# Two layers: linear attention with routed experts, gated attention with channel mixing

A Trainium2 kernel in Tile, and a series of changes to it. Each change is traced through the code, then its result is given.

Sixteen batches of 512 tokens are handled in four groups of four. `dispatch` normalises and routes a group and scatters its rows to expert slots in DRAM, `slot_tiles` runs the experts over 40 slot tiles, and `layers(g)` runs the first layer for group g beside the second layer for group g-1. All of them are Python generators: the loop over `jobs` always advances the job with the smallest time, so step counts and step sizes fix the order in which instructions and tiles are written. PSUM is split into tag `big` (three tiles of two banks) and tag `one` (two tiles of one bank), which fills the eight banks that the Trainium skill's page "PSUM — Partial Sum Buffer" gives. Tile supplies the semaphores; manual dependencies order the accumulating matmuls of `linear_attention` and the scattered rows.

## The inputs

The reference program's inputs, by name, type and shape:

~~~text
L0_attn_x: float32 [16, 512, 128]
L0_attn_Wq: float32 [128, 128]
L0_attn_Wk: float32 [128, 128]
L0_attn_Wv: float32 [128, 128]
L0_attn_Wo: float32 [128, 128]
L0_ffn_router_w: float32 [8, 128]
L0_ffn_w_fc: float32 [8, 512, 128]
L0_ffn_w_proj: float32 [8, 128, 512]
L0_ffn_shared_fc: float32 [512, 128]
L0_ffn_shared_proj: float32 [128, 512]
L1_attn_spectral_basis: float32 [2, 512, 32]
L1_attn_W_qkv: float32 [384, 128]
L1_attn_W_out: float32 [128, 128]
L1_attn_a: float32 []
L1_attn_b: float32 []
L1_attn_dt: float32 []
L1_ffn_W_r: float32 [128, 128]
L1_ffn_W_k: float32 [128, 128]
L1_ffn_W_v: float32 [128, 128]
L1_ffn_mu_r: float32 [128]
L1_ffn_mu_k: float32 [128]
~~~

## The kernel

This version passes the check below.

~~~python
from contextlib import ExitStack, nullcontext
import concourse.bass as bass
import concourse.tile as tile
from concourse import mybir
from concourse._compat import with_exitstack
F32 = mybir.dt.float32
I32 = mybir.dt.int32
U32 = mybir.dt.uint32
AF = mybir.ActivationFunctionType
ALU = mybir.AluOpType
AX = mybir.AxisListType
P = 128
B, T, D = 16, 512, 128
NT = T // P
E, FF = 8, 512
NF = FF // P
H, DH = 16, 8
NG = 4
LN_EPS = 1e-5
DEN_EPS = 1e-6
GS = 4
GT = GS * NT
QUAD = 4
SLOT_TILES = -(-((2 * GT * P + E * (P - 1)) // P) // QUAD) * QUAD
TAU = 12.5
HIDDEN = -(2.0 ** 100)
PAIR = 2 * DH
VPAD = (H - 1) * (PAIR + 2) + 32
QUERIES = ((3, (0,)), (3, (1,)), (2, (0,)), (2, (1,)), (1, (0, 1)), (0, (0, 1)))
KEYS = tuple((NT - 1 - t, parities) for t, parities in QUERIES)
_SMALL = (
    ("wqkv0", 3 * D), ("wo0", D), ("router", E), ("wqk1", 2 * NG * P), ("wv1", D), ("wo1", D),
    ("wr", D), ("wk", D), ("wv", D), ("mu_r", 1), ("mu_k", 1), ("a", 1), ("b", 1), ("dt", 1),
)
_STAYS = ("wo0", "router", "wv1", "wo1", "wr", "wk", "wv", "mu_r", "mu_k", "a", "b", "dt")
_CONST = (
    ("ident", P), ("causal", P), ("blocks", 8 * (PAIR + 2)), ("pick", 4), ("aug_q", T), ("aug_k", 2 * T), ("parity", 2),
    ("cos", NT * 4), ("sin", NT * 4), ("rank", E),
    ("upper", P), ("ones", P), ("tile", SLOT_TILES),
)
def _columns(layout):
    at, out = 0, {}
    for name, n in layout:
        out[name] = (at, at + n)
        at += n
    return out, at
_SMALL_AT, _SMALL_N = _columns(_SMALL)
_STAYS_AT, _STAYS_N = _columns([(name, n) for name, n in _SMALL if name in _STAYS])
_CONST_AT, _CONST_N = _columns(_CONST)
LAYER_STEPS = (23, 62, 44)
DISPATCH_STEPS = 11
SLOT_STEPS = 5 * SLOT_TILES // QUAD + 1
@with_exitstack
def two_layers(ctx: ExitStack, tc: tile.TileContext, x, small, const, w_fc, w_proj, out):
    nc = tc.nc
    V, S, G = nc.vector, nc.scalar, nc.gpsimd
    fixed = ctx.enter_context(tc.tile_pool(name="fixed", bufs=1))
    p2 = ctx.enter_context(tc.tile_pool(name="p2", bufs=2))
    p3 = ctx.enter_context(tc.tile_pool(name="p3", bufs=3))
    tiny = ctx.enter_context(tc.tile_pool(name="tiny", bufs=2))
    ps_big = ctx.enter_context(tc.tile_pool(name="ps_big", bufs=3, space=bass.MemoryType.PSUM))
    ps_one = ctx.enter_context(tc.tile_pool(name="ps_one", bufs=2, space=bass.MemoryType.PSUM))
    def big(name):
        return ps_big.tile([P, 2, 512], F32, tag="big", name=name)
    def one(name):
        return ps_one.tile([P, 512], F32, tag="one", name=name)
    def follows(i, first):
        tc.add_manual_dep(
            i.ins, first.ins.name,
            mybir.DependencyInfo(mybir.DependencyClass.NoSync, mybir.DependencyReason.DATA),
            reason="the first clears what the others add to",
        )
    const_sb = fixed.tile([P, _CONST_N], F32, tag="const", name="const_sb")
    small_sb = fixed.tile([P, _STAYS_N], F32, tag="small", name="small_sb")
    wfc_s = fixed.tile([P, FF], F32, tag="wfc_s", name="wfc_s")
    wpj_s = fixed.tile([P, NF, D], F32, tag="wpj_s", name="wpj_s")
    memory = ctx.enter_context(tc.tile_pool(name="memory", bufs=1, space=bass.MemoryType.DRAM))
    def load_x(b, tag, bufs):
        xs = p2.tile([P, NT, D], F32, tag=tag, name=f"{tag}_{b}", bufs=bufs)
        nc.sync.dma_start(xs, x[b].rearrange("(t p) d -> p t d", p=P))
        return xs
    passed = {
        (n, b): memory.tile([P, T], F32, tag=f"{n}{b}", name=f"{n}_{b}")
        for n in ("xnT", "x1") for b in range(B)
    }
    x_in = {b: load_x(b, "x_in", 2) for b in range(2)}
    nc.scalar.dma_start(const_sb, const)
    raw = {}
    for name in ("wqkv0", "wqk1"):
        lo, hi = _SMALL_AT[name]
        raw[name] = p3.tile([P, 1024], F32, tag="probs", name=f"raw_{name}", bufs=4)
        nc.sync.dma_start(raw[name][:, 0 : hi - lo], small[:, lo:hi])
    for names in (_STAYS[:2], _STAYS[2:]):
        (lo, _), (_, hi) = _SMALL_AT[names[0]], _SMALL_AT[names[-1]]
        (slo, _), (_, shi) = _STAYS_AT[names[0]], _STAYS_AT[names[-1]]
        nc.sync.dma_start(small_sb[:, slo:shi], small[:, lo:hi])
    nc.sync.dma_start(wfc_s, w_fc[:, E, :])
    nc.sync.dma_start(wpj_s, w_proj[:, E, :, :])
    def c_(name):
        lo, hi = _CONST_AT[name]
        return const_sb[:, lo:hi]
    def w_(name):
        lo, hi = _STAYS_AT[name]
        return small_sb[:, lo:hi]
    ident, causal = c_("ident"), c_("causal")
    blocks = c_("blocks").rearrange("p (s e) -> p s e", e=PAIR + 2)
    wqkv0 = fixed.tile([P, 3, D], F32, tag="wqkv0", name="wqkv0")
    given0 = raw["wqkv0"][:, 0 : 3 * D].rearrange("p (s u j e) -> p s u j e", s=3, u=2, j=4)
    for s in range(2):
        V.tensor_copy(
            wqkv0[:, s, :].rearrange("p (j u e) -> p u j e", u=2, j=4), given0[:, s, :, :, :]
        )
    V.tensor_copy(wqkv0[:, 2, :], raw["wqkv0"][:, 2 * D : 3 * D])
    rank = c_("rank").unsqueeze(1).to_broadcast([P, GT, E])
    cos = c_("cos").rearrange("p (t d) -> p t d", d=4)
    sin = c_("sin").rearrange("p (t d) -> p t d", d=4)
    aug_k = c_("aug_k").rearrange("p (o t) -> p o t", o=2)
    wqk1 = fixed.tile([P, 4, 4, 32], F32, tag="wqk1", name="wqk1")
    V.memset(wqk1, 0.0)
    given1 = raw["wqk1"].rearrange("p (su j o e) -> p su j o e", su=4, j=4, o=2)
    for o in range(2):
        V.tensor_copy(wqk1[:, :, :, o * DH : (o + 1) * DH], given1[:, :, :, o, 0:DH])
    omr = fixed.tile([P, 1], F32, tag="omr", name="omr")
    omk = fixed.tile([P, 1], F32, tag="omk", name="omk")
    V.tensor_scalar(omr, w_("mu_r"), -1.0, 1.0, ALU.mult, ALU.add)
    V.tensor_scalar(omk, w_("mu_k"), -1.0, 1.0, ALU.mult, ALU.add)
    alpha = fixed.tile([P, 1], F32, tag="alpha", name="alpha")
    rda = fixed.tile([P, 1], F32, tag="rda", name="rda")
    V.tensor_scalar_mul(alpha, w_("dt"), 1.0 / TAU)
    V.tensor_scalar(rda, alpha, w_("b"), 1.0, ALU.mult, ALU.add)
    V.reciprocal(rda, rda)
    V.tensor_mul(rda, rda, alpha)
    eps = fixed.tile([P, 1], F32, tag="eps", name="eps")
    V.memset(eps, LN_EPS)
    zeros = fixed.tile([P, 1, D], F32, tag="zeros", name="zeros")
    V.memset(zeros, 0.0)
    gate_bias = fixed.tile([P, 1], F32, tag="gate_bias", name="gate_bias")
    V.memset(gate_bias, -2.5)
    vpads = []
    for i in range(3):
        vp = fixed.tile([P, NT, VPAD], F32, tag=f"vpad{i}", name=f"vpad{i}")
        G.memset(vp, 0.0)
        vpads.append(vp)
    def by_head(vp):
        return vp[:, :, 0 : H * (PAIR + 2)].rearrange("p t (h e) -> p t h e", e=PAIR + 2)
    def strip(vp, t, head):
        return vp[:, t, head * (PAIR + 2) : head * (PAIR + 2) + 32]
    for vp in map(by_head, vpads):
        for o in range(2):
            G.memset(vp[:, :, o::2, PAIR + o : PAIR + o + 1], 1.0)
    vstrips = []
    for i in range(2):
        vs = fixed.tile([P, NT, 8, PAIR + 2], F32, tag=f"vstrips{i}", name=f"vstrips{i}")
        V.memset(vs, 1.0)
        vstrips.append(vs)
    states = []
    for i in range(NT - 1):
        st = fixed.tile([P, 8, 32], F32, tag=f"state{i}", name=f"state{i}")
        V.memset(st, 0.0)
        states.append(st)
    maxima = []
    for i in range(2):
        m = fixed.tile([P, NT, NG, 32], F32, tag=f"maxima{i}", name=f"maxima{i}")
        V.memset(m, 0.0)
        maxima.append(m)
    def layernorm_T(xs, xT, name):
        st = tiny.tile([P, NT, 6], F32, tag="ln_st", name=f"ln_st_{name}")
        mv = tiny.tile([P, NT, 2], F32, tag="ln_mv", name=f"ln_mv_{name}")
        for t in range(NT):
            V.bn_stats(st[:, t, :], xs[:, t, :])
            V.bn_aggr(mv[:, t, :], st[:, t, :])
        rstd = tiny.tile([P, NT], F32, tag="ln_rstd", name=f"ln_rstd_{name}")
        S.activation(rstd, mv[:, :, 1], AF.Sqrt, bias=eps, scale=1.0)
        V.reciprocal(rstd, rstd)
        xn = p2.tile([P, NT, D], F32, tag="xn", name=f"xn_{name}", bufs=GS + 1)
        for t in range(NT):
            V.tensor_scalar(
                xn[:, t, :], xs[:, t, :], mv[:, t, 0:1], rstd[:, t : t + 1], ALU.subtract, ALU.mult
            )
        pt = one(f"ln_ps_{name}")
        for t in range(NT):
            nc.tensor.transpose(pt[:, t * P : (t + 1) * P], xn[:, t, :], ident)
        S.copy(xT, pt)
        return xn
    def route(lg, g):
        def new(tag, n=E):
            return tiny.tile([P, GT, n], F32, tag=f"rt_{tag}", name=f"rt_{tag}_{g}", bufs=1)
        def kept(tag):
            return tiny.tile([P, GT, 1], F32, tag=f"rt_{tag}", name=f"rt_{tag}_{g}", bufs=2)
        def wide(a):
            return a.to_broadcast([P, GT, E])
        mx, sm, top, m1, m2 = new("mx", 1), new("sm", 1), new("top", 1), kept("m1"), kept("m2")
        pr, s1, s2, p_2 = new("pr"), new("s1"), new("s2"), new("p2")
        def row_max(o, i):
            V.tensor_reduce(o.rearrange("p t o -> p (t o)"), i, AX.X, ALU.max)
        def first(o, values, largest):
            V.tensor_tensor(o, values, wide(largest), ALU.is_equal)
            V.tensor_tensor(o, o, rank, ALU.mult)
            row_max(top, o)
            V.tensor_tensor(o, o, wide(top), ALU.is_equal)
        row_max(mx, lg)
        V.tensor_tensor(pr, lg, wide(mx), ALU.subtract)
        S.activation(pr, pr, AF.Exp)
        V.tensor_reduce(sm.rearrange("p t o -> p (t o)"), pr, AX.X, ALU.add)
        V.reciprocal(sm, sm)
        V.tensor_tensor(pr, pr, wide(sm), ALU.mult)
        row_max(m1, pr)
        first(s1, pr, m1)
        V.scalar_tensor_tensor(p_2, s1, -2.0, pr, ALU.mult, ALU.add)
        row_max(m2, p_2)
        first(s2, p_2, m2)
        V.tensor_tensor(sm, m1, m2, ALU.add)
        V.tensor_scalar_max(sm, sm, 1e-9)
        V.reciprocal(sm, sm)
        V.tensor_tensor(m1, m1, sm, ALU.mult)
        V.tensor_tensor(m2, m2, sm, ALU.mult)
        return s1, s2, m1, m2
    def places(s1, s2, g):
        def new(tag, shape, dtype=F32, bufs=1):
            return tiny.tile(shape, dtype, tag=f"pl_{tag}", name=f"pl_{tag}_{g}", bufs=bufs)
        both = new("both", [P, GT, E])
        V.tensor_tensor(both, s1, s2, ALU.add)
        pc = one(f"pl_ps_{g}")
        n = GT * E
        flat = both.rearrange("p t e -> p (t e)")
        nc.tensor.matmul(pc[:, 0:n], c_("upper"), flat, start=True, stop=True)
        nc.tensor.matmul(pc[:, n : 2 * n], c_("ones"), flat, start=True, stop=True)
        above = pc[:, 0:n].rearrange("p (t e) -> p t e", e=E)
        here = pc[:, n : 2 * n].rearrange("p (t e) -> p t e", e=E)
        sums = [new(f"sum{i}", [P, 2 * GT, E]) for i in range(2)]
        for a in sums:
            V.memset(a[:, 0:GT, :], 0.0)
        V.tensor_copy(sums[0][:, GT:, :], here)
        step, at = 1, 0
        while step < GT:
            a, o = sums[at], sums[1 - at]
            V.tensor_tensor(o[:, GT:, :], a[:, GT:, :], a[:, GT - step : 2 * GT - step, :], ALU.add)
            step, at = 2 * step, 1 - at
        upto = sums[at]
        tiles = [new(f"tiles{i}", [P, 2 * E]) for i in range(3)]
        for a in tiles:
            V.memset(a[:, 0:E], 0.0)
        own = tiles[2][:, E:]
        V.tensor_scalar(
            own, upto[:, 2 * GT - 1, :], 1.0 / P, (P / 2 - 0.5) / P, ALU.mult, ALU.add
        )
        V.tensor_scalar_add(own, own, 2.0 ** 23)
        V.tensor_scalar_add(own, own, -(2.0 ** 23))
        a, step, k = tiles[2], 1, 0
        while step < E:
            o = tiles[k]
            V.tensor_tensor(o[:, E:], a[:, E:], a[:, E - step : 2 * E - step], ALU.add)
            a, step, k = o, 2 * step, 1 - k
        ends = a[:, E:]
        base = new("base", [P, E])
        V.tensor_tensor(base, ends, own, ALU.subtract)
        V.tensor_scalar_mul(base, base, float(P))
        pos = new("pos", [P, GT, E])
        V.tensor_tensor(pos, above, upto[:, GT - 1 : 2 * GT - 1, :], ALU.add)
        V.tensor_tensor(pos, pos, base.unsqueeze(1).to_broadcast([P, GT, E]), ALU.add)
        slots = []
        for i, s in enumerate((s1, s2)):
            V.tensor_tensor(s, s, pos, ALU.mult)
            f = new("slotf", [P, GT])
            V.tensor_reduce(f, s, AX.X, ALU.add)
            slot = new(f"slot{i}", [P, GT], U32, bufs=2)
            V.tensor_copy(slot, f)
            slots.append(slot)
        ef = new("ef", [1, SLOT_TILES])
        V.memset(ef, 0.0)
        for e in range(E):
            V.scalar_tensor_tensor(
                ef, c_("tile")[0:1, :], ends[0:1, e : e + 1], ef, ALU.is_ge, ALU.add
            )
        V.tensor_scalar_min(ef, ef, E - 1.0)
        expert = new("expert", [1, SLOT_TILES], I32, bufs=2)
        V.tensor_copy(expert, ef)
        return slots, expert
    def tokens_to_heads(o, name):
        pt = one(f"oh_{name}")
        for t in range(NT):
            nc.tensor.transpose(pt[:, t * P : (t + 1) * P], o[:, t, :], ident)
        oT = p2.tile([P, T], F32, tag="o", name=f"oT_{name}", bufs=4)
        S.copy(oT, pt)
        return oT
    def linear_attention(xnT, b):
        vp, vs = vpads[0], vstrips[b % 2]
        vh = by_head(vp)
        qr = p2.tile([P, NT, 2 * D], F32, tag="qr", name=f"qr_{b}", bufs=1)
        for tp in range(NT // 2):
            pq = big(f"qkv_{b}_{tp}")
            for i in range(2):
                t = 2 * tp + i
                nc.tensor.matmul(
                    pq[:, i, 0 : 3 * D], xnT[:, t * P : (t + 1) * P],
                    wqkv0.rearrange("p s d -> p (s d)"), start=True, stop=True,
                )
            ts_ = slice(2 * tp, 2 * tp + 2)
            by_cos = p2.tile([P, 2, 2 * D], F32, tag="by_cos", name=f"by_cos_{b}_{tp}", bufs=1)
            by_sin = p2.tile([P, 2, 2 * D], F32, tag="by_sin", name=f"by_sin_{b}_{tp}", bufs=1)
            qk = pq[:, :, 0 : 2 * D].rearrange("p t (n d) -> p t n d", d=4)
            for o, table in ((by_cos, cos), (by_sin, sin)):
                V.tensor_tensor(
                    o.rearrange("p t (n d) -> p t n d", d=4), qk,
                    table[:, ts_, :].unsqueeze(2).to_broadcast([P, 2, 2 * H * 2, 4]), ALU.mult,
                )
            v = pq[:, :, 2 * D : 3 * D]
            S.copy(vs[:, ts_, :, 0:PAIR], v.rearrange("p t (s e) -> p t s e", e=PAIR))
            for o in range(2):
                S.copy(
                    vh[:, ts_, o::2, o * DH : (o + 1) * DH],
                    v.rearrange("p t (s o d) -> p t s o d", o=2, d=DH)[:, :, :, o, :],
                )
            def halves(a):
                return a.rearrange("p t (h two d) -> p (t h) two d", two=2, d=4)
            c, s, r = halves(by_cos), halves(by_sin), halves(qr[:, ts_, :])
            V.tensor_tensor(r[:, :, 0, :], c[:, :, 0, :], s[:, :, 1, :], ALU.subtract)
            V.tensor_tensor(r[:, :, 1, :], s[:, :, 0, :], c[:, :, 1, :], ALU.add)
            yield
        ex = p2.tile([P, NT, 2 * D], F32, tag="hid", name=f"phi_{b}", bufs=4)
        V.tensor_scalar_min(ex, qr, 0.0)
        S.activation(ex, ex, AF.Exp)
        V.scalar_tensor_tensor(qr, qr, 0.0, ex, ALU.max, ALU.add)
        yield
        pst = one(f"state_{b}")
        for t in range(NT - 1):
            nc.tensor.matmul(
                pst[:, 0 : 8 * (PAIR + 2)], qr[:, t, D : 2 * D],
                vs[:, t, :, :].rearrange("p s e -> p (s e)"),
                start=(t == 0), stop=(t == NT - 2), skip_group_check=True,
            )
            V.tensor_tensor(
                states[t][:, :, 0 : PAIR + 2],
                pst[:, 0 : 8 * (PAIR + 2)].rearrange("p (s e) -> p s e", e=PAIR + 2), blocks,
                ALU.mult,
            )
            yield
        pts = big(f"qkT_ps_{b}")
        for s in range(2):
            for t in range(NT):
                nc.tensor.transpose(
                    pts[:, s, t * P : (t + 1) * P], qr[:, t, s * D : (s + 1) * D], ident
                )
        qT = p2.tile([P, T], F32, tag="qT", name=f"q0T_{b}", bufs=4)
        S.copy(qT, pts[:, 0, :])
        kT = p2.tile([P, T], F32, tag="qT", name=f"k0T_{b}", bufs=4)
        S.copy(kT, pts[:, 1, :])
        qms = []
        for u in range(2):
            qm = p2.tile([P, 2, T], F32, tag="kT", name=f"q0m_{b}_{u}", bufs=3)
            for o in range(2):
                r = 2 * u + o
                S.activation(qm[:, o, :], pts[:, 0, :], AF.Copy, scale=c_("pick")[:, r : r + 1])
            qms.append(qm)
        yield
        def scores(t):
            scs = [big(f"sc0_{b}_{t}_{pr}") for pr in range(2)]
            cols = slice(t * P, (t + 1) * P)
            for u in range(2):
                for j in range(4):
                    rows = slice(32 * j, 32 * j + 32)
                    nc.tensor.matmul(
                        scs[j // 2][:, j % 2, 2 * u * P : 2 * (u + 1) * P].rearrange(
                            "p (o q) -> p o q", o=2
                        ),
                        kT[rows, cols], qms[u][rows, :, cols], start=True, stop=True,
                    )
            ams = []
            for pr, sc in enumerate(scs):
                am = p3.tile([P, 2, 512], F32, tag="probs", name=f"am_{b}_{t}_{pr}", bufs=4)
                V.tensor_tensor(
                    am.rearrange("p j (t q) -> p (j t) q", q=P),
                    sc.rearrange("p j (t q) -> p (j t) q", q=P),
                    causal.unsqueeze(1).to_broadcast([P, 2 * NT, P]), ALU.mult,
                )
                ams.append(am)
            return ams
        def part(t, u):
            c = (2 * (t % 2) + u) * P
            return slice(c, c + P)
        def from_before(po, tp):
            done = []
            for t in (2 * tp, 2 * tp + 1):
                for u in range(2) if t else ():
                    done.append(nc.tensor.matmul(
                        po[:, part(t, u)],
                        states[t - 1][:, 4 * u : 4 * u + 4, :].rearrange("p j e -> p (j e)"),
                        qT[:, t * P : (t + 1) * P], start=not done, stop=False,
                        skip_group_check=True,
                    ))
            for i in done[1:]:
                follows(i, done[0])
            return done[0]
        def by_values(po, ams, t, first):
            for u in range(2):
                for o in range(2):
                    c = (2 * u + o) * P
                    for j in range(4):
                        follows(nc.tensor.matmul(
                            po[32 * j : 32 * j + 32, part(t, u)], strip(vp, t, 8 * u + 2 * j + o),
                            ams[j // 2][:, j % 2, c : c + P], start=False, stop=(o == 1),
                            skip_group_check=True,
                        ), first)
        o = p2.tile([P, NT, D], F32, tag="o", name=f"o0n_{b}", bufs=4)
        def finish(po, tp):
            oT = p2.tile([P, T], F32, tag="oTs", name=f"oTs0_{b}_{tp}", bufs=4)
            S.copy(oT, po)
            ph = one(f"ho_a0_{b}_{tp}")
            for c in range(0, 4 * P, P):
                nc.tensor.transpose(ph[:, c : c + P], oT[:, c : c + P], ident)
            ho = ph.rearrange("p (s e) -> p s e", e=32)
            den = tiny.tile([P, 16, 2], F32, tag="den", name=f"den_{b}_{tp}")
            V.tensor_scalar_max(den, ho[:, :, PAIR : PAIR + 2], DEN_EPS)
            V.reciprocal(den, den)
            V.tensor_tensor(
                o[:, 2 * tp : 2 * tp + 2, :].rearrange("p t (s o d) -> p (t s) o d", o=2, d=DH),
                ho[:, :, 0:PAIR].rearrange("p s (o d) -> p s o d", d=DH),
                den.unsqueeze(3).to_broadcast([P, 16, 2, DH]), ALU.mult,
            )
        ams = scores(0)
        for t in range(NT):
            yield
            ahead = scores(t + 1) if t + 1 < NT else None
            yield
            if t % 2 == 0:
                po = one(f"o0_{b}_{t // 2}")
                first = from_before(po, t // 2)
            by_values(po, ams, t, first)
            yield
            ams = ahead
            if t % 2:
                finish(po, t // 2)
                yield
        return tokens_to_heads(o, f"a0_{b}")
    def shared_expert(b, xnT, oT):
        xs = load_x(b, "xs", 2)
        hs = [
            p2.tile([P, 2, T], F32, tag="hid", name=f"h_{b}_{fp}", bufs=4) for fp in range(2)
        ]
        for fp in range(2):
            ph = big(f"h_ps_{b}_{fp}")
            for i in range(2):
                f = 2 * fp + i
                nc.tensor.matmul(
                    ph[:, i, :], wfc_s[:, f * P : (f + 1) * P], xnT, start=True, stop=True
                )
            hf = hs[fp]
            S.activation(hf, ph, AF.Relu)
            (V if fp else G).tensor_tensor(hf, hf, hf, ALU.mult)
            yield
        py = one(f"y_{b}").rearrange("p (t d) -> p t d", d=D)
        for t in range(NT):
            cols = slice(t * P, (t + 1) * P)
            nc.tensor.matmul(py[:, t, :], oT[:, cols], w_("wo0"), start=True, stop=False)
            for f in range(NF):
                nc.tensor.matmul(
                    py[:, t, :], hs[f // 2][:, f % 2, cols], wpj_s[:, f, :], start=False, stop=(f == NF - 1)
                )
        V.tensor_tensor(xs, py, xs, ALU.add)
        nc.sync.dma_start(passed["x1", b], xs.rearrange("p t d -> p (t d)"))
        yield
    rows_in, rows_out, routed = {}, {}, {}
    def dispatch(g):
        rows = memory.tile([SLOT_TILES * P, D], F32, tag=f"rows{g}", name=f"rows_{g}")
        clear = nc.sync.dma_start(
            rows.rearrange("(n p) d -> p n d", p=P), zeros.to_broadcast([P, SLOT_TILES, D])
        ).ins
        lg = tiny.tile([P, GT, E], F32, tag="lg", name=f"lg_{g}", bufs=1)
        xns = []
        for k in range(GS):
            b = g * GS + k
            if b not in x_in:
                x_in[b] = load_x(b, "x_in", 2)
            xnT = p2.tile([P, T], F32, tag="xnT", name=f"xnT_{b}")
            xns.append(layernorm_T(x_in.pop(b), xnT, f"0_{b}"))
            nc.sync.dma_start(passed["xnT", b], xnT)
            pl = one(f"rt_ps_{b}")
            for t in range(NT):
                nc.tensor.matmul(
                    pl[:, t * E : (t + 1) * E], xnT[:, t * P : (t + 1) * P], w_("router"),
                    start=True, stop=True,
                )
            S.copy(
                lg[:, k * NT : (k + 1) * NT, :].rearrange("p t e -> p (t e)"), pl[:, 0 : NT * E]
            )
            yield
        s1, s2, share1, share2 = route(lg, g)
        yield
        slots, expert = places(s1, s2, g)
        yield
        sent = []
        for k in range(GS):
            for t in range(NT):
                for slot in slots:
                    i = nc.gpsimd.indirect_dma_start(
                        out=rows[:, :],
                        out_offset=bass.IndirectOffsetOnAxis(
                            ap=slot[:, k * NT + t : k * NT + t + 1], axis=0
                        ),
                        in_=xns[k][:, t, :], in_offset=None,
                    ).ins
                    for before in sent:
                        tc.declare_no_dep(i, before, reason="the slots differ")
                    after(i, [clear])
                    sent.append(i)
            yield
        rows_in[g] = (rows, sent)
        routed[g] = (slots, (share1, share2), expert)
    def after(i, others):
        for o in others:
            tc.add_manual_dep(
                i, o.name,
                mybir.DependencyInfo(mybir.DependencyClass.Sync, mybir.DependencyReason.DATA),
                reason="any of them may have written the rows",
            )
    def slot_tiles(g):
        rows, sent = rows_in.pop(g)
        expert = routed[g][2]
        results = memory.tile([SLOT_TILES * P, D], F32, tag=f"results{g}", name=f"results_{g}")
        def fetch_rows(q):
            xg = p2.tile([P, QUAD, D], F32, tag="xg", name=f"xg_{g}_{q}")
            i = nc.sync.dma_start(
                xg, rows[q * QUAD * P : (q + 1) * QUAD * P, :].rearrange("(i p) d -> p i d", p=P)
            )
            after(i.ins, sent)
            return xg
        last = []
        def fetch_weights(n):
            with tc.issue_after(last[-2].ins) if len(last) > 1 else nullcontext():
                e = nc.sync.value_load(expert[0:1, n : n + 1], min_val=0, max_val=E - 1)
            wf = p2.tile([P, FF], F32, tag="wf", name=f"wf_{g}_{n}", bufs=4)
            nc.sync.dma_start(wf, w_fc[:, bass.ds(e, 1), :].rearrange("p o f -> p (o f)"))
            wp = p2.tile([P, NF, D], F32, tag="wp", name=f"wp_{g}_{n}", bufs=4)
            last.append(nc.sync.dma_start(
                wp, w_proj[:, bass.ds(e, 1), :, :].rearrange("p o f d -> p (o f) d")
            ))
            return wf, wp
        def columns(xg, q):
            pt = one(f"xgT_ps_{g}_{q}")
            for i in range(QUAD):
                nc.tensor.transpose(pt[:, i * P : (i + 1) * P], xg[:, i, :], ident)
            xgT = p2.tile([P, QUAD * P], F32, tag="xgT", name=f"xgT_{g}_{q}")
            S.copy(xgT, pt)
            return xgT
        def hidden(xgT, ws, q, pair):
            ph = big(f"hg_ps_{g}_{q}_{pair}")
            for ii in range(2):
                i = 2 * pair + ii
                for f in range(NF):
                    nc.tensor.matmul(
                        ph[:, ii, f * P : (f + 1) * P], ws[ii][0][:, f * P : (f + 1) * P],
                        xgT[:, i * P : (i + 1) * P], start=True, stop=True,
                    )
            h = p2.tile([P, 2, FF], F32, tag="hid", name=f"hg_{g}_{q}_{pair}", bufs=4)
            S.activation(h, ph, AF.Relu)
            (V if pair else G).tensor_tensor(h, h, h, ALU.mult)
            return h
        def project(h, ws, n):
            py = one(f"yg_ps_{g}_{n}")
            for ii in range(2):
                for f in range(NF):
                    nc.tensor.matmul(
                        py[:, ii * P : (ii + 1) * P], h[:, ii, f * P : (f + 1) * P],
                        ws[ii][1][:, f, :], start=(f == 0), stop=(f == NF - 1),
                    )
            y = p2.tile([P, 2, D], F32, tag="yg", name=f"yg_{g}_{n}")
            S.copy(y.rearrange("p i d -> p (i d)"), py[:, 0 : 2 * D])
            nc.sync.dma_start(
                results[n * P : (n + 2) * P, :].rearrange("(i p) d -> p i d", p=P), y
            )
        before = None
        for q in range(SLOT_TILES // QUAD):
            xgT = columns(fetch_rows(q), q)
            yield
            for pair in range(2):
                n = q * QUAD + 2 * pair
                ws = [fetch_weights(n + ii) for ii in range(2)]
                h = hidden(xgT, ws, q, pair)
                yield
                if before is not None:
                    project(*before)
                    yield
                before = (h, ws, n)
        project(*before)
        rows_out[g] = results
        yield
    def combine(x1, b):
        g, k = divmod(b, GS)
        slots, shares, _ = routed[g]
        for j in range(2):
            y = p2.tile([P, NT, D], F32, tag="back", name=f"back_{b}_{j}", bufs=2)
            for t in range(NT):
                n = k * NT + t
                nc.gpsimd.indirect_dma_start(
                    out=y[:, t, :], out_offset=None, in_=rows_out[g][:, :],
                    in_offset=bass.IndirectOffsetOnAxis(ap=slots[j][:, n : n + 1], axis=0),
                )
            for t in range(NT):
                n = k * NT + t
                V.scalar_tensor_tensor(
                    x1[:, t, :], y[:, t, :], shares[j][:, n, :], x1[:, t, :],
                    ALU.mult, ALU.add,
                )
            yield
    def gate_factor(sums, b):
        n = NT * H
        def new(tag):
            return tiny.tile([P, n], F32, tag=f"gf_{tag}", name=f"gf_{tag}_{b}", bufs=1)
        rl, en, sc, cur, v, w, z, g = (new(x) for x in ("rl", "en", "sc", "cur", "v", "w", "z", "g"))
        V.reciprocal(rl, sums)
        V.tensor_mul(en, sums, rl)
        V.tensor_scalar_max(sc, en, 1e-6)
        V.reciprocal(cur, sc)
        V.tensor_mul(cur, cur, en)
        S.activation(g, en, AF.Tanh, bias=gate_bias, scale=5.0)
        V.tensor_scalar(g, g, 0.45, 0.55, ALU.mult, ALU.add)
        V.tensor_mul(cur, cur, g)
        V.tensor_scalar_mul(v, cur, w_("dt"))
        V.tensor_scalar(w, v, w_("a"), rda, ALU.add, ALU.mult)
        V.tensor_scalar(v, v, 3.0, -3.0, ALU.min, ALU.max)
        V.tensor_scalar(w, w, 3.0, -3.0, ALU.min, ALU.max)
        V.tensor_mul(z, v, v)
        V.tensor_mul(z, z, v)
        V.scalar_tensor_tensor(z, z, -1.0 / 3.0, v, ALU.mult, ALU.add)
        V.tensor_sub(z, z, w)
        V.tensor_add(z, z, cur)
        V.scalar_tensor_tensor(v, z, w_("dt"), v, ALU.mult, ALU.add)
        V.tensor_scalar(v, v, 3.0, -3.0, ALU.min, ALU.max)
        V.tensor_mul(v, v, sc)
        S.activation(g, v, AF.Tanh, scale=0.5)
        V.tensor_scalar(g, g, 0.25, 0.75, ALU.mult, ALU.add)
        V.tensor_mul(z, en, g)
        V.tensor_scalar_add(z, z, 1e-8)
        V.reciprocal(z, z)
        V.tensor_mul(rl, rl, g)
        V.tensor_mul(rl, rl, z)
        return rl
    def values(xT, b):
        vp = vpads[1 + b % 2]
        pv = one(f"v1_{b}")
        for t in range(NT):
            cols = slice(t * P, (t + 1) * P)
            nc.tensor.matmul(pv[:, cols], xT[:, cols], w_("wv1"), start=True, stop=True)
        for o in range(2):
            S.copy(
                by_head(vp)[:, :, o::2, o * DH : (o + 1) * DH],
                pv.rearrange("p (t s o d) -> p t s o d", t=NT, o=2, d=DH)[:, :, :, o, :],
            )
        return vp
    def operands(xT, b, u):
        ps = big(f"qk1_{b}_{u}")
        for i in range(2):
            nc.tensor.matmul(
                ps[:, i, :], wqk1[:, 2 * i + u, :, :].rearrange("p j e -> p (j e)"), xT,
                start=True, stop=True,
            )
        qa = p2.tile([P, T], F32, tag="qT", name=f"qa_{b}_{u}", bufs=4)
        V.tensor_tensor(qa, ps[:, 0, :], c_("aug_q"), ALU.add)
        ka = p2.tile([P, 2, T], F32, tag="kT", name=f"ka_{b}_{u}", bufs=3)
        for o in range(2):
            V.scalar_tensor_tensor(
                ka[:, o, :], ps[:, 1, :], c_("parity")[:, o : o + 1], aug_k[:, o, :],
                ALU.mult, ALU.add,
            )
        yield
        mx = maxima[u]
        for t, parities in QUERIES:
            n, m = (t + 1) * P, len(parities)
            scs = [big(f"sc1_{b}_{u}_{parities[0]}_{t}_{pr}") for pr in range(2)]
            for j in range(4):
                r = 32 * j
                nc.tensor.matmul(
                    scs[j // 2][:, j % 2, 0 : m * n].rearrange("p (o k) -> p o k", o=m),
                    qa[r : r + 32, t * P : (t + 1) * P],
                    ka[r : r + 32, parities[0] : parities[0] + m, 0:n], start=True, stop=True,
                )
            for pr, sc in enumerate(scs):
                V.tensor_reduce(
                    mx[:, t, 2 * pr : 2 * pr + 2, PAIR + parities[0] : PAIR + parities[0] + m],
                    sc[:, :, 0 : m * n].rearrange("p j (o k) -> p j o k", o=m), AX.X, ALU.max,
                )
            yield
        pm = one(f"mx1_{b}_{u}")
        for t in range(NT):
            nc.tensor.transpose(
                pm[:, t * P : (t + 1) * P], mx[:, t, :, :].rearrange("p j e -> p (j e)"), ident
            )
        V.tensor_tensor(qa, qa, pm, ALU.subtract)
        yield
        return qa, ka
    def weighted(qm, ka, vp, b, u, ahead):
        got = None
        po = one(f"o1_{b}_{u}")
        def probabilities(kc, parities):
            n, m = T - kc * P, len(parities)
            scs = [big(f"st1_{b}_{u}_{parities[0]}_{kc}_{pr}") for pr in range(2)]
            for i, o in enumerate(parities):
                for j in range(4):
                    r = 32 * j
                    nc.tensor.matmul(
                        scs[j // 2][:, j % 2, i * n : (i + 1) * n],
                        ka[r : r + 32, o, kc * P : (kc + 1) * P], qm[r : r + 32, kc * P : T],
                        start=True, stop=True,
                    )
            exs = []
            for pr, sc in enumerate(scs):
                ex = p3.tile(
                    [P, 2, 512], F32, tag="probs", name=f"ex_{b}_{u}_{parities[0]}_{kc}_{pr}", bufs=4
                )
                S.activation(ex[:, :, 0 : m * n], sc[:, :, 0 : m * n], AF.Exp, scale=DH ** -0.5)
                exs.append(ex)
            return exs
        def by_values(exs, kc, parities):
            n = T - kc * P
            for i, o in enumerate(parities):
                for j in range(4):
                    nc.tensor.matmul(
                        po[32 * j : 32 * j + 32, kc * P : T], strip(vp, kc, 8 * u + 2 * j + o),
                        exs[j // 2][:, j % 2, i * n : (i + 1) * n], start=(o == 0 and kc == 0),
                        stop=(o == 1 and kc == NT - 1), skip_group_check=True,
                    )
        before = None
        for kc, parities in KEYS:
            exs = probabilities(kc, parities)
            yield
            if before is not None:
                by_values(*before)
            before = (exs, kc, parities)
            for _ in range(2):
                try:
                    next(ahead)
                except StopIteration as done:
                    got = done.value or got
                yield
        by_values(*before)
        oT = p2.tile([P, T], F32, tag="oTs", name=f"oTs1_{b}_{u}", bufs=4)
        S.copy(oT, po)
        yield
        return oT, got or (yield from ahead)
    def gated(oTs, b):
        sums = tiny.tile([P, NT, H], F32, tag="sums", name=f"sums_{b}")
        o = p2.tile([P, NT, D], F32, tag="o", name=f"o1n_{b}", bufs=4)
        for tp in range(NT // 2):
            po = one(f"ho_a1_{b}_{tp}")
            for i in range(2):
                t = 2 * tp + i
                for u in range(2):
                    c = (2 * i + u) * P
                    nc.tensor.transpose(po[:, c : c + P], oTs[u][:, t * P : (t + 1) * P], ident)
            ho = po.rearrange("p (s e) -> p s e", e=32)
            ts_ = slice(2 * tp, 2 * tp + 2)
            V.tensor_copy(
                sums[:, ts_, :].rearrange("p t (s o) -> p (t s) o", o=2), ho[:, :, PAIR : PAIR + 2]
            )
            S.copy(o[:, ts_, :].rearrange("p t (s e) -> p (t s) e", e=PAIR), ho[:, :, 0:PAIR])
            yield
        fac = gate_factor(sums.rearrange("p t h -> p (t h)"), b)
        ov = o.rearrange("p t (h d) -> p (t h) d", d=DH)
        V.tensor_tensor(ov, ov, fac.unsqueeze(2).to_broadcast([P, NT * H, DH]), ALU.mult)
        yield
        return tokens_to_heads(o, f"a1_{b}")
    def channel_mix(x1, xp, b):
        mixed = []
        for tag, mu, om in (("xr", "mu_r", omr), ("xk", "mu_k", omk)):
            m = p2.tile([P, T], F32, tag=tag, name=f"{tag}_{b}", bufs=1)
            V.tensor_scalar_mul(m, xp[:, 0:T], om)
            V.scalar_tensor_tensor(m, xp[:, 1 : T + 1], w_(mu), m, ALU.mult, ALU.add)
            mixed.append(m)
        xr, xk = mixed
        pk = one(f"cm_k_{b}")
        nc.tensor.matmul(pk, w_("wk"), xk, start=True, stop=True)
        kk = xk
        S.activation(kk, pk, AF.Relu)
        G.tensor_tensor(kk, kk, kk, ALU.mult)
        pr = one(f"cm_r_{b}")
        for t in range(NT):
            cols = slice(t * P, (t + 1) * P)
            nc.tensor.matmul(pr[:, cols], xr[:, cols], w_("wr"), start=True, stop=True)
        rr = p2.tile([P, T], F32, tag="rr", name=f"rr_{b}", bufs=3)
        S.activation(rr, pr, AF.Tanh, scale=0.5)
        G.tensor_scalar(rr, rr, 0.5, 0.5, ALU.mult, ALU.add)
        yield
        pv = one(f"cm_v_{b}")
        for t in range(NT):
            cols = slice(t * P, (t + 1) * P)
            nc.tensor.matmul(pv[:, cols], kk[:, cols], w_("wv"), start=True, stop=True)
        V.tensor_tensor(rr, rr, pv, ALU.mult)
        G.tensor_tensor(rr, rr, x1.rearrange("p t d -> p (t d)"), ALU.add)
        return rr
    def tail(oTs, base, b):
        oT = yield from gated(oTs, b)
        py = one(f"y1_{b}")
        for t in range(NT):
            cols = slice(t * P, (t + 1) * P)
            nc.tensor.matmul(py[:, cols], oT[:, cols], w_("wo1"), start=True, stop=True)
        V.tensor_tensor(base, base, py, ALU.add)
        nc.sync.dma_start(
            out[b].rearrange("(t p) d -> p t d", p=P), base.rearrange("p (t d) -> p t d", d=D)
        )
        yield
    def beside(main, behind):
        for _ in main:
            yield
            for k in list(behind):
                if next(k, k) is k:
                    behind.remove(k)
    def together(*generators):
        left, got = list(enumerate(generators)), [None] * len(generators)
        while left:
            for i, k in list(left):
                try:
                    next(k)
                except StopIteration as done:
                    got[i] = done.value
                    left.remove((i, k))
            yield
        return got
    def first_layer(b, behind):
        if not 0 <= b < B:
            return
        xnT = p2.tile([P, T], F32, tag="xnT_in", name=f"xnT_in_{b}")
        nc.sync.dma_start(xnT, passed["xnT", b])
        oT = yield from linear_attention(xnT, b)
        behind.append(shared_expert(b, xnT, oT))
    def head(b):
        if not 0 <= b < B:
            return None
        x1 = p2.tile([P, NT, D], F32, tag="x1", name=f"x1_{b}")
        nc.sync.dma_start(x1.rearrange("p t d -> p (t d)"), passed["x1", b])
        yield from combine(x1, b)
        xp = p2.tile([P, T + 1], F32, tag="xp", name=f"xp_{b}", bufs=2)
        G.memset(xp[:, 0:1], 0.0)
        layernorm_T(x1, xp[:, 1 : T + 1], f"1_{b}")
        yield
        base = yield from channel_mix(x1, xp, b)
        yield
        vp = values(xp[:, 1 : T + 1], b)
        yield
        qm, ka = yield from operands(xp[:, 1 : T + 1], b, 0)
        return xp, base, vp, qm, ka
    def body(b, state, behind):
        xp, base, vp, qm, ka = state
        o0, (qm, ka) = yield from weighted(
            qm, ka, vp, b, 0, operands(xp[:, 1 : T + 1], b, 1)
        )
        o1, _ = yield from weighted(qm, ka, vp, b, 1, iter(()))
        behind.append(tail([o0, o1], base, b))
    def layers(g):
        behind = []
        def main():
            state = None
            for k in range(GS):
                b0, b1 = g * GS + k, (g - 1) * GS + k
                if g < groups:
                    _, state = yield from together(first_layer(b0, behind), head(b1))
                elif k == 0:
                    state = yield from head(b1)
                if state:
                    after = head(b1 + 1) if g == groups and k + 1 < GS else iter(())
                    _, state = yield from together(body(b1, state, behind), after)
        yield from beside(main(), behind)
        for k in behind:
            yield from k
    groups = B // GS
    jobs = []
    for g in range(groups):
        jobs.append([g - 0.9, 0.4 / DISPATCH_STEPS, dispatch(g)])
        start = max(g - 0.2, 0.25)
        jobs.append([start, (g + 0.8 - start) / SLOT_STEPS, slot_tiles(g)])
    stages = [
        [float(g), 1.0 / (GS * LAYER_STEPS[(g > 0) + (g == groups)]), layers(g)]
        for g in range(groups + 1)
    ]
    jobs.append(stages.pop(0))
    while jobs:
        job = min(jobs, key=lambda j: j[0])
        job[0] += job[1]
        if next(job[2], jobs) is jobs:
            jobs.remove(job)
            if stages and job[2].__name__ == "layers":
                jobs.append(stages.pop(0))
                jobs[-1][0] = max(jobs[-1][0], job[0])
def _constants():
    import numpy as np
    f = np.float32
    c = {}
    c["ident"] = np.eye(P, dtype=f)
    i = np.arange(P)
    c["causal"] = (i[None, :] >= i[:, None]).astype(f)
    e = np.arange(PAIR + 2)
    head = np.where(e < PAIR, e // DH, e - PAIR)[None, None, :] + 2 * np.arange(8)[None, :, None]
    row = (i // DH) % 4
    row = 8 * (row // 2) + 2 * (i // 32) + row % 2
    c["blocks"] = (head == row[:, None, None]).astype(f).reshape(P, -1)
    c["pick"] = ((i // DH) % 4 == np.arange(4)[:, None]).T.astype(f)
    aug_q, aug_k = np.zeros((4, 32, T), f), np.zeros((4, 32, 2, T), f)
    parity = np.zeros((4, 32, 2), f)
    for o in range(2):
        aug_k[:, PAIR + o, o] = 1.0
        parity[:, o * DH : (o + 1) * DH, o] = 1.0
    for t in range(NT):
        aug_q[:, PAIR + 2 + t, t * P : t * P + P // 2] = HIDDEN
        aug_k[:, PAIR + 2 + t, :, t * P + P // 2 : (t + 1) * P] = 1.0
    c["aug_q"], c["aug_k"] = aug_q.reshape(P, T), aug_k.reshape(P, 2 * T)
    c["parity"] = parity.reshape(P, 2)
    inv = (f(10000.0) ** (-np.arange(4, dtype=f) / f(4))).astype(f)
    ang = (np.arange(T, dtype=f)[:, None] * inv[None, :]).astype(f)
    for name, fn in (("cos", np.cos), ("sin", np.sin)):
        c[name] = fn(ang).astype(f).reshape(NT, P, 4).transpose(1, 0, 2).reshape(P, NT * 4)
    c["rank"] = np.tile(np.arange(E, 0, -1, dtype=f), (P, 1))
    c["upper"] = (i[None, :] > i[:, None]).astype(f)
    c["ones"] = np.ones((P, P), f)
    c["tile"] = np.tile(np.arange(SLOT_TILES, dtype=f), (P, 1))
    return np.concatenate([c[name] for name, _ in _CONST], axis=1)
def kernel(**inputs):
    import numpy as np
    import concourse.bacc as bacc
    from concourse.bass_utils import run_bass_kernel_spmd
    x = np.asarray(inputs["L0_attn_x"])
    def given(name):
        return np.asarray(inputs[name])
    def column(name):
        return np.broadcast_to(given(name).reshape(-1, 1), (P, 1))
    wq, wk, wv = np.split(given("L1_attn_W_qkv"), 3, axis=0)
    padded = np.zeros((D, 2, H, 32), x.dtype)
    padded[:, 0, :, :DH] = wq.T.reshape(D, H, DH)
    padded[:, 1, :, :DH] = wk.T.reshape(D, H, DH)
    s = {
        "wqkv0": np.concatenate([given(f"L0_attn_W{n}").T for n in "qkv"], axis=1),
        "wo0": given("L0_attn_Wo").T,
        "router": given("L0_ffn_router_w").T,
        "wqk1": padded.reshape(D, 2 * NG * P),
        "wv1": wv.T,
        "wo1": given("L1_attn_W_out").T,
        "wr": given("L1_ffn_W_r").T,
        "wk": given("L1_ffn_W_k").T,
        "wv": given("L1_ffn_W_v").T,
        "mu_r": column("L1_ffn_mu_r"),
        "mu_k": column("L1_ffn_mu_k"),
        "a": column("L1_attn_a"),
        "b": column("L1_attn_b"),
        "dt": column("L1_attn_dt"),
    }
    w_fc = np.concatenate([given("L0_ffn_w_fc"), given("L0_ffn_shared_fc")[None]])
    w_proj = np.concatenate([given("L0_ffn_w_proj"), given("L0_ffn_shared_proj")[None]])
    arrays = {
        "in_x": x,
        "in_small": np.concatenate([s[name] for name, _ in _SMALL], axis=1),
        "in_const": _constants(),
        "in_w_fc": w_fc.transpose(2, 0, 1),
        "in_w_proj": w_proj.reshape(E + 1, D, NF, P).transpose(3, 0, 2, 1),
    }
    arrays = {k: np.ascontiguousarray(v) for k, v in arrays.items()}
    nc = bacc.Bacc("TRN2", target_bir_lowering=False, num_devices=1)
    args = [
        nc.dram_tensor(k, v.shape, mybir.dt.from_np(v.dtype), kind="ExternalInput").ap()
        for k, v in arrays.items()
    ]
    args.append(nc.dram_tensor("out_0", (B, T, D), F32, kind="ExternalOutput").ap())
    with tile.TileContext(nc) as tc:
        two_layers(tc, *args)
    r = run_bass_kernel_spmd(nc, [arrays], core_ids=[0])
    return r.results[0]["out_0"]
~~~

## The check

Each version is built for the chip and then run in the instruction-level simulator with its race detector on. The run must end, and the outputs must be finite and agree with the reference within bounds. A version can fail by a data race (a PSUM bank conflict among them), a semaphore race, a deadlock, NaN or inf, wrong values, a read of memory that it has not written, or a refusal by the build. The simulator fills memory that was never written with NaN and refuses most reads of bytes that still belong to an earlier tile. Tile gives a tile its slot at its first write; tiles of one tag take their slots in the order in which the code first writes them, while other ready work may be reordered; a deadlock over slots is found when the kernel is built.

## Change 1, to the kernel above

~~~diff
--- before.py
+++ after.py
@@ -47,7 +47,7 @@
 _SMALL_AT, _SMALL_N = _columns(_SMALL)
 _STAYS_AT, _STAYS_N = _columns([(name, n) for name, n in _SMALL if name in _STAYS])
 _CONST_AT, _CONST_N = _columns(_CONST)
-LAYER_STEPS = (23, 62, 44)
+LAYER_STEPS = (21, 58, 44)
 DISPATCH_STEPS = 11
 SLOT_STEPS = 5 * SLOT_TILES // QUAD + 1
 @with_exitstack
@@ -283,7 +283,7 @@
         oT = p2.tile([P, T], F32, tag="o", name=f"oT_{name}", bufs=4)
         S.copy(oT, pt)
         return oT
-    def linear_attention(xnT, b):
+    def linear_operands(xnT, b):
         vp, vs = vpads[0], vstrips[b % 2]
         vh = by_head(vp)
         qr = p2.tile([P, NT, 2 * D], F32, tag="qr", name=f"qr_{b}", bufs=1)
@@ -334,7 +334,7 @@
                 pst[:, 0 : 8 * (PAIR + 2)].rearrange("p (s e) -> p s e", e=PAIR + 2), blocks,
                 ALU.mult,
             )
-            yield
+        yield
         pts = big(f"qkT_ps_{b}")
         for s in range(2):
             for t in range(NT):
@@ -353,6 +353,10 @@
                 S.activation(qm[:, o, :], pts[:, 0, :], AF.Copy, scale=c_("pick")[:, r : r + 1])
             qms.append(qm)
         yield
+        return qT, kT, qms
+    def linear_attention(operands, b):
+        vp = vpads[0]
+        qT, kT, qms = operands
         def scores(t):
             scs = [big(f"sc0_{b}_{t}_{pr}") for pr in range(2)]
             cols = slice(t * P, (t + 1) * P)
@@ -459,7 +463,7 @@
         V.tensor_tensor(xs, py, xs, ALU.add)
         nc.sync.dma_start(passed["x1", b], xs.rearrange("p t d -> p (t d)"))
         yield
-    rows_in, rows_out, routed = {}, {}, {}
+    rows_in, rows_out, routed, ready = {}, {}, {}, {}
     def dispatch(g):
         rows = memory.tile([SLOT_TILES * P, D], F32, tag=f"rows{g}", name=f"rows_{g}")
         clear = nc.sync.dma_start(
@@ -689,7 +693,7 @@
         yield
         return qa, ka
     def weighted(qm, ka, vp, b, u, ahead):
-        got = None
+        got, ahead = None, iter(ahead)
         po = one(f"o1_{b}_{u}")
         def probabilities(kc, parities):
             n, m = T - kc * P, len(parities)
@@ -815,12 +819,18 @@
                     left.remove((i, k))
             yield
         return got
-    def first_layer(b, behind):
+    def first_operands(b):
         if not 0 <= b < B:
             return
         xnT = p2.tile([P, T], F32, tag="xnT_in", name=f"xnT_in_{b}")
         nc.sync.dma_start(xnT, passed["xnT", b])
-        oT = yield from linear_attention(xnT, b)
+        got = yield from linear_operands(xnT, b)
+        ready[b] = (xnT, got)
+    def first_layer(b, behind):
+        if b not in ready:
+            yield from first_operands(b)
+        xnT, got = ready.pop(b)
+        oT = yield from linear_attention(got, b)
         behind.append(shared_expert(b, xnT, oT))
     def head(b):
         if not 0 <= b < B:
@@ -838,12 +848,12 @@
         yield
         qm, ka = yield from operands(xp[:, 1 : T + 1], b, 0)
         return xp, base, vp, qm, ka
-    def body(b, state, behind):
+    def body(b, state, behind, ahead):
         xp, base, vp, qm, ka = state
         o0, (qm, ka) = yield from weighted(
             qm, ka, vp, b, 0, operands(xp[:, 1 : T + 1], b, 1)
         )
-        o1, _ = yield from weighted(qm, ka, vp, b, 1, iter(()))
+        o1, _ = yield from weighted(qm, ka, vp, b, 1, ahead)
         behind.append(tail([o0, o1], base, b))
     def layers(g):
         behind = []
@@ -857,7 +867,9 @@
                     state = yield from head(b1)
                 if state:
                     after = head(b1 + 1) if g == groups and k + 1 < GS else iter(())
-                    _, state = yield from together(body(b1, state, behind), after)
+                    _, state = yield from together(
+                        body(b1, state, behind, first_operands(g * GS + k + 1)), after
+                    )
         yield from beside(main(), behind)
         for k in behind:
             yield from k
~~~

The change splits `linear_attention` into `linear_operands` and the rest, lets `body` run the next batch's operands beside its second `weighted`, parks them in `ready`, and sets `LAYER_STEPS` to (21, 58, 44). Two things are to be checked: whether the `qT` and `kT` slots held through `ready` are released without a cycle, and whether `pl_ps` in `places` never waits on work queued behind it in tag `one`.

Tag `qT` has 4 slots and `kT` has 3. A parked batch's `first_operands` runs inside the second `weighted`, after all code of the previous `linear_attention` and of the first `weighted`, so only the `qa` and `ka` of u=1 are still in use. The parked `q0T` and `k0T` take freed `qT` slots, and two `q0m` tiles plus that `ka` fill `kT` exactly. The next `ka` takes the slot of the u=1 `ka`, whose last reader is in `probabilities`, written before the next `head`. Every release rests on earlier code.

`places` is step six of `dispatch(g)`, at g - 0.9 + 5·0.4/11: 1.2818 and 2.2818. `rt_m1` has two slots, freed for group 2 by `combine` of batch 3, whose `x1` slot batch 1 frees at the end of `channel_mix`. Stage 0 takes 83 steps of 1/84, so stage 1 starts at 1.0. Batch 4 costs 20 + 39 rounds, and `head(1)` writes `cm_v` in its fifth step, at 1 + 63/232 = 1.2716. Stage 1 takes 225 steps of 1/232; with batch 8 parked, `cm_v` of batch 5 comes at 2 + 58/232 = 2.25. Both precede `pl_ps`.

Verdict: it passes the check.

Result: the version passed the check.

## Change 2, to the kernel above

~~~diff
--- before.py
+++ after.py
@@ -611,26 +611,31 @@
         V.tensor_mul(en, sums, rl)
         V.tensor_scalar_max(sc, en, 1e-6)
         V.reciprocal(cur, sc)
+        yield
         V.tensor_mul(cur, cur, en)
         S.activation(g, en, AF.Tanh, bias=gate_bias, scale=5.0)
         V.tensor_scalar(g, g, 0.45, 0.55, ALU.mult, ALU.add)
         V.tensor_mul(cur, cur, g)
+        yield
         V.tensor_scalar_mul(v, cur, w_("dt"))
         V.tensor_scalar(w, v, w_("a"), rda, ALU.add, ALU.mult)
         V.tensor_scalar(v, v, 3.0, -3.0, ALU.min, ALU.max)
         V.tensor_scalar(w, w, 3.0, -3.0, ALU.min, ALU.max)
+        yield
         V.tensor_mul(z, v, v)
         V.tensor_mul(z, z, v)
         V.scalar_tensor_tensor(z, z, -1.0 / 3.0, v, ALU.mult, ALU.add)
         V.tensor_sub(z, z, w)
         V.tensor_add(z, z, cur)
         V.scalar_tensor_tensor(v, z, w_("dt"), v, ALU.mult, ALU.add)
+        yield
         V.tensor_scalar(v, v, 3.0, -3.0, ALU.min, ALU.max)
         V.tensor_mul(v, v, sc)
         S.activation(g, v, AF.Tanh, scale=0.5)
         V.tensor_scalar(g, g, 0.25, 0.75, ALU.mult, ALU.add)
         V.tensor_mul(z, en, g)
         V.tensor_scalar_add(z, z, 1e-8)
+        yield
         V.reciprocal(z, z)
         V.tensor_mul(rl, rl, g)
         V.tensor_mul(rl, rl, z)
@@ -754,7 +759,7 @@
             )
             S.copy(o[:, ts_, :].rearrange("p t (s e) -> p (t s) e", e=PAIR), ho[:, :, 0:PAIR])
             yield
-        fac = gate_factor(sums.rearrange("p t h -> p (t h)"), b)
+        fac = yield from gate_factor(sums.rearrange("p t h -> p (t h)"), b)
         ov = o.rearrange("p t (h d) -> p (t h) d", d=DH)
         V.tensor_tensor(ov, ov, fac.unsqueeze(2).to_broadcast([P, NT * H, DH]), ALU.mult)
         yield
~~~

The change turns `gate_factor` into a generator with five yields and has `gated` call it through `yield from`. Two things are to be checked: whether one tail's single-buffered `gf_` tiles are finished with before the next tail first writes them, and whether the added steps at the end of `layers` leave the next stage's `x1` releases ahead of `pl_ps` in tag `one`.

The `gf_` tiles have one buffer per tag. A tail now yields 9 times and is stepped once per round of `main`, while the next tail is appended 61 rounds later, or 39 in the last stage. A trailing tail is exhausted by `for k in behind: yield from k` before its stage ends. No two unfinished tails share these tiles.

That exhaustion costs steps. Stage 1 has 4·(22 + 39) = 244 rounds, and its last tail brings it to 253 calls of 1/248. Stage 1 starts at 1.0, so stage 2 starts at 2 + 5/248. The fifth step of `head(5)` is call 66, which creates `cm_v` at 2 + 70/248 = 2.28226. `dispatch(3)` writes `pl_ps` at 2.1 + 5·0.4/11 = 2.28182, ahead of it in tag `one`.

`pl_ps` needs `both`, which is added up from what `route` returns, and `route` needs an `rt_m1` slot; groups 1 and 2 hold both. Group 1's is freed by `combine` of batch 7, which waits for an `x1` slot held by batches 5 and 6. Batch 5 frees its slot in the final add of `channel_mix`, after `cm_v`. `cm_v` cannot be written before `pl_ps`, and the circle is closed.

Verdict: it deadlocks.

Result: the version deadlocked.

~~~text
DeadlockException: Deadlock detected!
Tile x1_7_10875 (needed by I-10876, InstDMACopy from kernel.py::834) is waiting for a slot of tag 'x1' of pool 'p2' (bufs=2); all of that tag's slots are held by x1_5_8695, x1_6_9865.
Tile xnT_in_11_10860 (needed by I-10861, InstDMACopy from kernel.py::827) is waiting for a slot of tag 'xnT_in' of pool 'p2' (bufs=2); all of that tag's slots are held by xnT_in_10_9850, xnT_in_9_8680.
Tile xp_7_10958 (needed by I-10959, InstMemset from kernel.py::837) is waiting for a slot of tag 'xp' of pool 'p2' (bufs=2); all of that tag's slots are held by xp_5_8775, xp_6_9936.
Tile xs_11_11386 (needed by I-11387, InstDMACopy from kernel.py::80) is waiting for a slot of tag 'xs' of pool 'p2' (bufs=2); all of that tag's slots are held by xs_10_10375, xs_9_9320.
[cut]
~~~

## Change 3, to the kernel above

~~~diff
--- before.py
+++ after.py
@@ -616,6 +616,7 @@
         V.tensor_scalar(g, g, 0.45, 0.55, ALU.mult, ALU.add)
         V.tensor_mul(cur, cur, g)
         V.tensor_scalar_mul(v, cur, w_("dt"))
+        yield
         V.tensor_scalar(w, v, w_("a"), rda, ALU.add, ALU.mult)
         V.tensor_scalar(v, v, 3.0, -3.0, ALU.min, ALU.max)
         V.tensor_scalar(w, w, 3.0, -3.0, ALU.min, ALU.max)
@@ -625,6 +626,7 @@
         V.tensor_sub(z, z, w)
         V.tensor_add(z, z, cur)
         V.scalar_tensor_tensor(v, z, w_("dt"), v, ALU.mult, ALU.add)
+        yield
         V.tensor_scalar(v, v, 3.0, -3.0, ALU.min, ALU.max)
         V.tensor_mul(v, v, sc)
         S.activation(g, v, AF.Tanh, scale=0.5)
@@ -634,6 +636,7 @@
         V.reciprocal(z, z)
         V.tensor_mul(rl, rl, g)
         V.tensor_mul(rl, rl, z)
+        yield
         return rl
     def values(xT, b):
         vp = vpads[1 + b % 2]
@@ -754,7 +757,7 @@
             )
             S.copy(o[:, ts_, :].rearrange("p t (s e) -> p (t s) e", e=PAIR), ho[:, :, 0:PAIR])
             yield
-        fac = gate_factor(sums.rearrange("p t h -> p (t h)"), b)
+        fac = yield from gate_factor(sums.rearrange("p t h -> p (t h)"), b)
         ov = o.rearrange("p t (h d) -> p (t h) d", d=DH)
         V.tensor_tensor(ov, ov, fac.unsqueeze(2).to_broadcast([P, NT * H, DH]), ALU.mult)
         yield
~~~

The change makes `gate_factor` a generator with three yields, the last just before its return, and has `gated` use `yield from`. Two things are to be checked: whether `rl` keeps its `gf_rl` slot until `gated` has multiplied `ov` by `fac`, and whether the later start of the following `layers` stage keeps `channel_mix` ahead of the `pl_ps` tile wherever `combine` needs its `x1` slot.

`rl` is written last by `V.tensor_mul(rl, rl, z)`, and the last yield comes after it. When the tail resumes, `gated` receives `rl` as `fac` and multiplies it into `ov`. That multiply is a reader of the `gf_rl` tile, and the slot is released only after all its readers. The next tail's `V.reciprocal(rl, sums)` is written later: a tail has 7 yields, tails inside a stage are 61 rounds apart (39 in the last stage), and a trailing tail is drained before its stage ends. The slot holds through the multiply.

Stage 0 takes 91 steps of 1/92 and has no tail, so stage 1 starts at 1.0; there `cm_v` of batch 1 comes in call 66, at 1 + 65/248 = 1.2621, before `pl_ps` at 1.2818. Stage 1 has 244 rounds and 7 tail steps, 251 calls of 1/248, so stage 2 starts at 2 + 3/248.

Batch 5's `cm_v` then comes at 2 + 68/248 = 2.2742, before `pl_ps` of group 3 at 2.2818. The `x1` slot that `combine` of batch 7 needs is thus freed by work ahead of `pl_ps`, and `rt_m1` follows. There is no `dispatch(4)`.

Verdict: it passes the check.

Result: the version passed the check.

## Change 4, on top of change 3

~~~diff
--- before.py
+++ after.py
@@ -611,32 +611,35 @@
         V.tensor_mul(en, sums, rl)
         V.tensor_scalar_max(sc, en, 1e-6)
         V.reciprocal(cur, sc)
+        yield
         V.tensor_mul(cur, cur, en)
         S.activation(g, en, AF.Tanh, bias=gate_bias, scale=5.0)
         V.tensor_scalar(g, g, 0.45, 0.55, ALU.mult, ALU.add)
         V.tensor_mul(cur, cur, g)
+        yield
         V.tensor_scalar_mul(v, cur, w_("dt"))
-        yield
         V.tensor_scalar(w, v, w_("a"), rda, ALU.add, ALU.mult)
         V.tensor_scalar(v, v, 3.0, -3.0, ALU.min, ALU.max)
         V.tensor_scalar(w, w, 3.0, -3.0, ALU.min, ALU.max)
+        yield
         V.tensor_mul(z, v, v)
         V.tensor_mul(z, z, v)
         V.scalar_tensor_tensor(z, z, -1.0 / 3.0, v, ALU.mult, ALU.add)
         V.tensor_sub(z, z, w)
+        yield
         V.tensor_add(z, z, cur)
         V.scalar_tensor_tensor(v, z, w_("dt"), v, ALU.mult, ALU.add)
-        yield
         V.tensor_scalar(v, v, 3.0, -3.0, ALU.min, ALU.max)
         V.tensor_mul(v, v, sc)
+        yield
         S.activation(g, v, AF.Tanh, scale=0.5)
         V.tensor_scalar(g, g, 0.25, 0.75, ALU.mult, ALU.add)
         V.tensor_mul(z, en, g)
         V.tensor_scalar_add(z, z, 1e-8)
+        yield
         V.reciprocal(z, z)
         V.tensor_mul(rl, rl, g)
         V.tensor_mul(rl, rl, z)
-        yield
         return rl
     def values(xT, b):
         vp = vpads[1 + b % 2]
~~~

The change replaces the three yields in `gate_factor` with six at other points, none of them directly before the return. Two things are to be checked: whether the `gf_` tiles, with one buffer each, are never shared by two unfinished tails, and whether the trailing tail's extra steps keep the next stage's `x1` releases ahead of the `pl_ps` tile that waits for `rt_m1`.

A tail has 4 yields outside `gate_factor` and now 6 inside it, 10 in all. It is stepped once per round of `main`; the next tail is appended 61 rounds later (39 in the last stage), and a trailing one is drained by `yield from k` before its stage ends. Two unfinished tails never share a `gf_` tile.

Stage 1 starts at 1.0 and has 244 rounds plus 10 steps of its trailing tail: 254 calls of 1/248. Stage 2 therefore starts at 2 + 6/248. `head(5)` begins in its call 62. The fourth step, which creates `cm_k` and `cm_r`, comes at 2 + 70/248 = 2.2823, and the fifth, with `cm_v`, at 2 + 71/248 = 2.2863. `dispatch(3)` writes `pl_ps` at 2.1 + 5·0.4/11 = 2.2818, so all three stand behind it in tag `one`.

`pl_ps` waits for `route`, which waits for one of two `rt_m1` slots, held by groups 1 and 2. `combine` of batch 7 would free group 1's, but needs one of two `x1` slots, held by batches 5 and 6. Batch 5 releases `x1` at the end of `channel_mix`, which needs those three `one` tiles. They wait for `pl_ps`.

Verdict: it deadlocks.

Result: the version deadlocked.

~~~text
DeadlockException: Deadlock detected!
Tile x1_7_10887 (needed by I-10888, InstDMACopy from kernel.py::835) is waiting for a slot of tag 'x1' of pool 'p2' (bufs=2); all of that tag's slots are held by x1_5_8695, x1_6_9865.
Tile xp_7_10958 (needed by I-10959, InstMemset from kernel.py::838) is waiting for a slot of tag 'xp' of pool 'p2' (bufs=2); all of that tag's slots are held by xp_5_8775, xp_6_9936.
Tile xnT_in_11_10872 (needed by I-10873, InstDMACopy from kernel.py::828) is waiting for a slot of tag 'xnT_in' of pool 'p2' (bufs=2); all of that tag's slots are held by xnT_in_10_9850, xnT_in_9_8680.
Tile xs_11_11386 (needed by I-11387, InstDMACopy from kernel.py::80) is waiting for a slot of tag 'xs' of pool 'p2' (bufs=2); all of that tag's slots are held by xs_10_10387, xs_9_9320.
[cut]
~~~

## Change 5, on top of change 3

~~~diff
--- before.py
+++ after.py
@@ -636,7 +636,6 @@
         V.reciprocal(z, z)
         V.tensor_mul(rl, rl, g)
         V.tensor_mul(rl, rl, z)
-        yield
         return rl
     def values(xT, b):
         vp = vpads[1 + b % 2]
~~~

The change removes the yield that stood directly before `return rl`, leaving two yields in `gate_factor`. Two things are to be checked: whether `fac` still receives `rl` with its `gf_rl` slot intact through the multiply into `ov`, and whether the resulting length of the last tail starts the next `layers` stage early enough for its `x1` releases to precede `pl_ps` in tag `one`.

After the second yield, `gate_factor` runs through `V.tensor_mul(rl, rl, z)` to `return rl` in one step. `yield from` hands `rl` to `fac`, and `gated` multiplies it into `ov` in that same step. The multiply counts as a reader of the `gf_rl` tile, so the single slot is held until it is done. The next tail's first write to `gf_rl` is written later, because a tail of 6 yields ends well inside the 61 rounds (39 in the last stage) between tails, and a trailing one is drained before its stage ends.

Stage 1 has 4·61 = 244 rounds and 6 steps for its last tail, 250 calls of 1/248 from 1.0. Stage 2 starts at 2 + 2/248. `head(5)` creates `cm_v` in call 66, at 2 + 67/248 = 2.2702, and `dispatch(3)` writes `pl_ps` at 2.1 + 5·0.4/11 = 2.2818.

For group 2, stage 1 follows a stage without tails and starts at 1.0; `cm_v` of batch 1 comes at 1 + 65/248 = 1.2621, before 1.2818. Each of these two `x1` releases rests on `one` tiles that precede `pl_ps`, so `combine` of batches 3 and 7 can free the `rt_m1` slots that `route` takes.

Verdict: it passes the check.

Result: the version passed the check.

## Change 6, to the kernel above

~~~diff
--- before.py
+++ after.py
@@ -47,7 +47,7 @@
 _SMALL_AT, _SMALL_N = _columns(_SMALL)
 _STAYS_AT, _STAYS_N = _columns([(name, n) for name, n in _SMALL if name in _STAYS])
 _CONST_AT, _CONST_N = _columns(_CONST)
-LAYER_STEPS = (23, 62, 44)
+LAYER_STEPS = (21, 58, 44)
 DISPATCH_STEPS = 11
 SLOT_STEPS = 5 * SLOT_TILES // QUAD + 1
 @with_exitstack
~~~

The change sets `LAYER_STEPS` to (21, 58, 44) and leaves every generator's yields as they were. Two things are to be checked: whether the start times of successive `layers` stages stay aligned with `dispatch` so that `pl_ps` waits on no later `one` tile through `rt_m1` and `x1`, and whether `slot_tiles` can fetch its rows without waiting on a `combine` ordered behind its own `one` tiles.

`linear_attention` yields 21 times, so each batch of stage 0 costs 22 rounds; with the last `shared_expert` the stage takes 91 steps. At 1/84 each, it ends at 91/84 = 1.0833, and stage 1 starts there instead of at 1.0. Batch 4 costs 22 + 39 = 61 rounds, so `head(1)` begins at 1.0833 + 61/232 = 1.3463. `dispatch(2)` still writes `pl_ps` at 1.1 + 5·0.4/11 = 1.2818. Every `one` tile of `layernorm_T` and `channel_mix` for batch 1 stands behind it.

`pl_ps` needs `both`, which needs `route`, which needs an `rt_m1` slot; groups 0 and 1 hold the two. `combine` of batch 3 would free group 0's, but waits for an `x1` slot, and batches 1 and 2 hold both. Batch 1 releases its slot at the end of `channel_mix`, whose `one` tiles wait for `pl_ps`. The circle is closed.

`slot_tiles(2)` starts at 1.8. `combine` uses no `one` tile, and the `channel_mix` it rests on, at 1.3635, is ahead of that, so this place adds no circle; its rows never arrive because the scatters wait for `places`.

Verdict: it deadlocks.

Result: the version deadlocked.

~~~text
DeadlockException: Deadlock detected!
Tile pl_sum0_3_8504 (needed by I-8506, InstMemset from kernel.py::232) is waiting for a slot of tag 'pl_sum0' of pool 'tiny' (bufs=1); all of that tag's slots are held by pl_sum0_2_4227.
Tile pl_sum1_3_8505 (needed by I-8507, InstMemset from kernel.py::232) is waiting for a slot of tag 'pl_sum1' of pool 'tiny' (bufs=1); all of that tag's slots are held by pl_sum1_2_4228.
Tile pl_tiles1_3_8514 (needed by I-8517, InstMemset from kernel.py::242) is waiting for a slot of tag 'pl_tiles1' of pool 'tiny' (bufs=1); all of that tag's slots are held by pl_tiles1_2_4237.
Tile pl_tiles2_3_8515 (needed by I-8518, InstMemset from kernel.py::242) is waiting for a slot of tag 'pl_tiles2' of pool 'tiny' (bufs=1); all of that tag's slots are held by pl_tiles2_2_4238.
[cut]
~~~
